# A change to a kernel

A Trainium2 kernel in raw Bass. Each change is traced through the code before it is run; then its result is given, and at the end why.

## The inputs

From the reference program:

~~~python
kernel_name = 'mk_adaln_d2_jaxref_r8_3ce3ea'
~~~

The reference program's inputs, by name, type and shape:

~~~text
L0_attn_x: float32 [16, 256, 128]
L0_attn_Wq: float32 [128, 128]
L0_attn_bq: float32 [128]
L0_attn_Wk: float32 [128, 128]
L0_attn_bk: float32 [128]
L0_attn_Wv: float32 [128, 128]
L0_attn_bv: float32 [128]
L0_attn_Wpos: float32 [128, 128]
L0_attn_Wout: float32 [128, 128]
L0_attn_bout: float32 [128]
L0_attn_u_bias: float32 [16, 8]
L0_attn_v_bias: float32 [16, 8]
L0_attn_ln_gamma: float32 [128]
L0_attn_ln_beta: float32 [128]
L0_ffn_router_w: float32 [8, 128]
L0_ffn_w_gate: float32 [8, 256, 128]
L0_ffn_w_up: float32 [8, 256, 128]
L0_ffn_w_down: float32 [8, 128, 256]
L0_c: float32 [16, 128]
L0_wmod: float32 [128, 768]
L1_attn_wq: float32 [128, 128]
L1_attn_bq: float32 [128]
L1_attn_wk: float32 [128, 128]
L1_attn_bk: float32 [128]
L1_attn_wv: float32 [128, 128]
L1_attn_bv: float32 [128]
L1_attn_wo: float32 [128, 128]
L1_attn_bo: float32 [128]
L1_ffn_w_gate: float32 [352, 128]
L1_ffn_w_up: float32 [352, 128]
L1_ffn_w_down: float32 [128, 352]
L1_c: float32 [16, 128]
L1_wmod: float32 [128, 768]
~~~

## The kernel

This version passes the check below. Parts that the changes do not touch are left out, as marked.

~~~python
import itertools
from contextlib import ExitStack
import numpy as np
import concourse.bass as bass
from concourse import mybir
F32 = mybir.dt.float32
F16 = mybir.dt.float16
I32 = mybir.dt.int32
ALU = mybir.AluOpType
ACT = mybir.ActivationFunctionType
AX_X = mybir.AxisListType.X
B, T, D = 16, 256, 128
H, DH = 16, 8
N = B * T
# ... lines 15 to 19 left out
NPOS = 2 * T - 1
ND = D + H
SCALE = float(DH) ** -0.5
C_POS, C_BD, C_ID, C_OWN, C_TOT = 0, 512, 640, 768, 784
WS = 64.0
VW = DH + 1
BANKS = (0, 4, 2, 6, 1, 5, 3, 7)
NAT_K, NAT_QV, NAT_QU = 0, 2, 4
FIRST = 3
def shape_constants():
    c = np.zeros((128, C_TOT), np.float32)
    pos = np.arange(T, dtype=np.float32)[:, None]
    div = np.exp(np.arange(0, D, 2, dtype=np.float32) * np.float32(-np.log(10000.0) / D))
    ang = (pos * div).astype(np.float32)
    near = np.stack([np.sin(ang), np.cos(ang)], -1).reshape(T, D)
    far = np.stack([np.sin(-ang), np.cos(-ang)], -1).reshape(T, D)
    c[:, C_POS:C_POS + NPOS] = np.concatenate([near[::-1], far[1:]], 0).T
    r = np.arange(128)
    c[:, C_BD:C_BD + 128] = (r[:, None] // DH == r[None, :] // DH)
    c[:, C_ID:C_ID + 128] = np.eye(128)
    own = r[:, None] % 64 // 8
    c[:, C_OWN:C_OWN + 8] = own == np.arange(8)
    c[:, C_OWN + 8:C_OWN + 16] = 7 - own == np.arange(8)
    return c
class Chain:
    def __init__(self, eng, sem):
        self.eng, self.sem, self.n, self.base = eng, sem, 0, 0
    def __call__(self, ins):
        self.n += 1
        ins.then_inc(self.sem, 1)
        self.eng.wait_ge(self.sem, self.base + self.n)
class Later:
    def __init__(self, eng, sem):
        self.eng, self.sem, self.n = eng, sem, 0
# ... lines 54 to 56 left out
    def wait(self):
        self.eng.wait_ge(self.sem, self.n)
def adaln_program(nc, a, out):
    consts = nc.inline_tensor(shape_constants(), name="shape_constants").ap()
    khi_d = nc.dram_tensor("keys_high", [128, N], F16, kind="Internal").ap()
    k4_d = nc.dram_tensor("keys_strips", [H, 4, 3, DH, 1024], F16, kind="Internal").ap()
    qv_d = nc.dram_tensor("queries_position", [H, 2, DH, N], F16, kind="Internal").ap()
    qu_d = nc.dram_tensor("queries_content", [H, 2, DH, N], F16, kind="Internal").ap()
    qvb_d = nc.dram_tensor("queries_position_batched", [128, N], F16, kind="Internal").ap()
    pos_d = nc.dram_tensor("positions_split", [H, 3, DH, 512], F16, kind="Internal").ap()
# ... lines 67 to 71 left out
    def sem(name):
        return outer.enter_context(nc.semaphore(name))
    with outer:
# ... lines 75 to 83 left out
        XX = sb("XX", [128, 4 * N], F16, outer)
        YY = sb("YY", [128, 4 * N], F16, outer)
# ... lines 86 to 88 left out
        XP, XC = ([XX[:, (2 * i + j) * N:(2 * i + j + 1) * N] for j in range(2)] for i in range(2))
        YP, YC = ([YY[:, (2 * i + j) * N // 2:(2 * i + j + 1) * N // 2] for j in range(2)] for i in range(2))
        WGN, WUN, WDN = (YY[:, N * i:N * i + N].bitcast(F32).rearrange("p (k d) -> p k d", k=16) for i in range(3))
# ... lines 92 to 94 left out
        YPD, YCD = ([YY[:, 2 * N + T * (2 * i + j):2 * N + T * (2 * i + j + 1)] for j in range(2)] for i in range(2))
# ... lines 96 to 101 left out
        REG = sb("REG", [128, 12288], F32, at)
# ... lines 103 to 107 left out
        NQB = sb("NQB", [128, N], F16, at)
        PT = sb("PT", [128, 2, 512], F16, at)
        KC = [sb(f"KC{j}", [128, 4, T], F16, at) for j in range(2)]
        TB = [sb(f"TB{j}", [128, 320], F16, at) for j in range(2)]
        TM = [sb(f"TM{j}", [128, 288], F16, at) for j in range(2)]
        KM = [sb(f"KM{j}", [128, T], F16, at) for j in range(2)]
        V = sb("V", [128, B * 2 * H * VW + 32], F32, at)
        MX = [sb(f"MX{j}", [128, 32], F32, at) for j in range(2)]
        OWN = sb("OWN", [128, 16], F16, at)
# ... lines 117 to 121 left out
        NAT = [REG[:, 2048 * j:2048 * j + 2048].bitcast(F16) for j in range(6)]
        OB = [REG[:, 11264 + 512 * j:11264 + 512 * j + 512] for j in range(2)]
        TMP = [REG[:, 10240 + 512 * j:10240 + 512 * j + 512] for j in range(2)]
        VB = V[:, 0:B * 2 * H * VW].rearrange("p (b j h e) -> p b j h e", b=B, j=2, e=VW)
# ... lines 126 to 175 left out
        gate_up = PS[:, 0:4, 0:FF].rearrange("p (u w) f -> p u w f", w=2)
        UNITS = [(2 * m, 2) for m in range(PAIRS - 1)] + [(NT - 2, 1), (NT - 1, 1)]
        U = len(UNITS)
        ff.close()
        ld_con, ld_pos, ld_w, ld_col = (sem(s) for s in ("ld_con", "ld_pos", "ld_w", "ld_col"))
        ld_x = [sem(f"ld_x{q}") for q in range(4)]
# ... lines 182 to 188 stand in the diff
        loop_per = [0]
        pre_ready, gap_ready, l_kkm, f_xt, f_q = (sem(s) for s in ("pre_ready", "gap_ready", "l_kkm", "f_xt", "f_q"))
        pe_prep, prep_done = sem("pe_prep"), sem("prep_done")
        h_ready, t_done, t_evac = sem("h_ready"), sem("t_done"), sem("t_evac")
        var_ready, rstd_ready = sem("var_ready"), sem("rstd_ready")
        proj, high_done, stage, v_mm, v_done = (sem(s) for s in ("proj", "high_done", "stage", "v_mm", "v_done"))
        zeroed = sem("zeroed")
        x_in = [sem(f"x_in{p}") for p in range(2)]
        y_in = [sem(f"y_in{p}") for p in range(2)]
        max_mm, max_done, neg_ready = (sem(s) for s in ("max_mm", "max_done", "neg_ready"))
        neg_in = [sem(f"neg_in{i}") for i in range(2)]
# ... lines 200 to 211 left out
        f_w, f_tr, f_ev, f_gu, f_sg, f_h, f_ht, f_hv, f_y, f_out = (sem(s) for s in (
            "f_w", "f_tr", "f_ev", "f_gu", "f_sg", "f_h", "f_ht", "f_hv", "f_y", "f_out"))
        f_ye, f_yg, x_round, f_xtr, f_wround = (sem(s) for s in ("f_ye", "f_yg", "x_round", "f_xtr", "f_wround"))
        stored = sem("stored")
        y_dense = [sem(f"y_dense{p}") for p in range(2)]
        y_wide = [sem(f"y_wide{p}") for p in range(2)]
# ... lines 218 to 224 stand in the diff
        def projection(c):
            kind, chunk = (1, c) if c < 6 else (0, c - 6) if c < 14 else (1, c - 8) if c < 16 else (2, c - 16)
            return kind, chunk, banks[c if c < 4 else (0, 1, 4, 5, 2, 3)[(c - 4) % 6]]
        def natural(c, part):
            kind, chunk, bank = projection(c)
            to = NAT[2 * kind + part][:, 512 * chunk:512 * chunk + 512]
            if kind == 1:
                return to.rearrange("p (i b) -> p i b", b=B), bank.rearrange("p (b i) -> p i b", b=B)
            return to, bank
        NORMS = ((1, 0), (1, 1), (1, 2), (2, 0), (1, 3), (2, 1), (2, 2), (2, 3))
        def turn(norm, q):
            return NORMS.index((norm, q)) + 1 if norm < 3 else 8 + 4 * (norm - 3) + q + 1
        FEATURES = [("q", c) for c in range(6)] + [("k", u) for u in range(8)] + [("q", 6), ("q", 7)] + [("k", u) for u in range(8, 16)]
        def feature(kind, n):
            return FEATURES.index((kind, n))
# ... lines 240 to 245 stand in the diff
        def bursts(h):
            if h == 0:
                slots = [(k, 1, g) for g, k in enumerate((2, 3, 4, 5, 7, 8, 9, 10))]
            else:
                slots = [(2 * g - 4, h + 1, g) for g in range(2, 8)]
            return [slot for slot in slots + [(12, h + 2, 0), (14, h + 2, 1)] if slot[1] < H]
# ... lines 252 to 256 left out
        def _(sp):
# ... lines 258 to 268 left out
            for i, w in enumerate(("Wq", "Wk", "Wv", "Wpos", "Wout")):
                sp.dma_start(WN[:, i, :], a["L0_attn_" + w]).then_inc(ld_w, 16)
            quarter(3)
            for i, v in enumerate(("bq", "bk", "u_bias", "v_bias", "ln_gamma", "ln_beta")):
                src = a["L0_attn_" + v]
                src = src.rearrange("(p o) -> p o", o=1) if len(src.shape) == 1 else \
                    src.rearrange("h (d o) -> (h d) o", o=1)
                sp.dma_start(COL[:, i:i + 1], src).then_inc(ld_col, 16)
            sp.dma_start(CON[:, :C_BD], consts[:, :C_BD]).then_inc(ld_pos, 16)
            for dst, v in ((BVR, "bv"), (BOUT, "bout")):
                sp.dma_start(dst[:, :], a["L0_attn_" + v].partition_broadcast(128)).then_inc(ld_col, 16)
            def positions(h):
                p = h % 2
                src = pos_d[h]
                window = bass.AP(src.tensor, src.offset, [[64, 4], [512, 3 * DH], [1, 319]])
                sp.dma_start(TB[p][0:96, 0:319], window).then_inc(x_in[p], 16)
            def maximum_positions(h):
                p = h % 2
                src = pos_d[h, 0]
                window = bass.AP(src.tensor, src.offset, [[32, 8], [512, DH], [1, 287]])
                for half in range(2):
                    sp.dma_start(TM[p][64 * half:64 * half + 64, 0:287], window).then_inc(y_in[p], 16)
            def key_operands(h):
                sp.dma_start(KC[h % 2][0:96, :, :].rearrange("p c j -> p (c j)"),
                             k4_d[h].rearrange("w k d x -> (w k d) x")).then_inc(x_in[h % 2], 16)
            def maximum_keys(h):
                sp.dma_start(KM[h % 2][:, :], khi_d[DH * h:DH * h + DH, :].rearrange("d (n j) -> n d j", n=B))\
                    .then_inc(y_in[h % 2], 16)
            def first_position_queries(h, strips):
                p, rows = h % 2, slice(DH * h, DH * h + DH)
                for j in strips:
                    cols = slice(1024 * (3 - j), 1024 * (3 - j) + 1024)
                    for k, part in enumerate(PARTS):
                        to = 24 * j + 8 * k
                        sp.dma_start(XP[p][to:to + 8, cols], NAT[NAT_QV + part][rows, cols]).then_inc(x_in[p], 16)
            def score_queries(h):
                p = h % 2
                both, high = qv_d[h].rearrange("k d x -> (k d) x"), qv_d[h, 0]
                for j in range(4):
                    cols = slice(1024 * (3 - j), 1024 * (3 - j) + 1024)
                    sp.dma_start(XP[p][24 * j:24 * j + 16, cols], both[:, cols]).then_inc(x_in[p], 16)
                    sp.dma_start(XP[p][24 * j + 16:24 * j + 24, cols], high[:, cols]).then_inc(x_in[p], 16)
                both, high = qu_d[h].rearrange("k d x -> (k d) x"), qu_d[h, 0]
                for w in range(4):
                    cols = slice(1024 * w, 1024 * w + 1024)
                    sp.dma_start(XC[p][24 * w:24 * w + 16, cols], both[:, cols]).then_inc(x_in[p], 16)
                    sp.dma_start(XC[p][24 * w + 16:24 * w + 24, cols], high[:, cols]).then_inc(x_in[p], 16)
            sp.wait_ge(prep_done, 4)
            for k, part in enumerate((0, 0, 1)):
                sp.dma_start(pos_d[:, k, :, 0:NPOS], PT[:, part, 0:NPOS]).then_inc(pos_out, 16)
            sp.wait_ge(pos_out, 48)
            def dense_position_queries(h):
                sp.dma_start(YPD[h % 2], qvb_d[DH * h:DH * h + DH, :].rearrange("d (k x) -> k d x", x=T))\
                    .then_inc(y_dense[h % 2] if h else position_dense, 16)
            def dense_content_queries(h):
                sp.dma_start(YCD[h % 2], qu_d[h, 0].rearrange("d (n t) -> n d t", n=B)).then_inc(y_dense[h % 2], 16)
            first = slice(0, FIRST * DH)
# ... lines 326 to 329 left out
            def first_keys(h):
                for k, part in enumerate((0, 0, 1)):
                    sp.dma_start(k4_d[h, :, k].rearrange("w d x -> d w x"),
                                 NAT[NAT_K + part][DH * h:DH * h + DH, :].rearrange("p (w x) -> p w x", w=4)).then_inc(k_first, 16)
            sp.wait_ge(high_done, 14)
            sp.dma_start(khi_d[first, :], NAT[NAT_K][first, :]).then_inc(khi_first, 16)
            sp.wait_ge(stage, 14)
            first_keys(0)
            sp.wait_ge(batched, 8)
            sp.dma_start(qvb_d[first, :], NQB[first, :]).then_inc(qvb_first, 16)
            first_keys(1)
            sp.wait_ge(khi_first, 16)
            maximum_keys(0)
            sp.wait_ge(qvb_first, 16)
            dense_position_queries(0)
            sp.wait_ge(k_first, 16 * 6)
# ... lines 346 to 354 stand in the diff
            dense_position_queries(2)
            dense_content_queries(2)
            first_position_queries(1, range(4))
            sp.wait_ge(max_mm, 8)
            maximum_positions(2)
# ... lines 360 to 370 stand in the diff
                    maximum_keys(h + 2)
                    dense_position_queries(h + 2)
                    dense_content_queries(h + 2)
                if h + 1 < H:
                    sp.wait_ge(st_mm, 8 * h)
                    positions(h + 1)
                    key_operands(h + 1)
                    score_queries(h + 1)
            sp.wait_ge(max_mm, 8 * H)
# ... lines 380 to 384 left out
            for i, w in enumerate(("wq", "wk", "wv", "wo")):
# ... lines 386 to 390 left out
            h, p = H - 1, (H - 1) % 2
            sp.wait_ge(ev_done, H)
            sp.wait_ge(den_in, 16 * (H - 2))
            sp.dma_start(den_d[p].rearrange("(g x) -> g x", g=4), EV[p][DH:128:32, :]).then_inc(t_den_out, 16)
            sp.wait_ge(t_den_out, 16)
            sp.wait_ge(rec_out, 16 * (H - 2))
            sp.dma_start(RC[p][:, :], den_d[p].rearrange("(p x) -> p x", p=128)).then_inc(t_den_in, 16)
            sp.wait_ge(rec_ready, H)
            sp.wait_ge(rec_in, 64 * (H - 2))
            sp.dma_start(rec_d[p].rearrange("(p x) -> p x", p=128), RC[p][:, :]).then_inc(t_rec_out, 16)
            sp.wait_ge(t_rec_out, 16)
            sp.wait_ge(norm_done, H - 2)
# ... lines 403 to 406 left out
            for g in range(4):
                sp.dma_start(R1[DH * h:DH * h + DH, :].rearrange("p (c g x) -> p c g x", c=4, g=4)[:, :, g],
                             EV[p][32 * g:32 * g + DH, :].rearrange("p (c x) -> p c x", c=4)).then_inc(t_num_out, 16)
            sp.wait_ge(zeroed, 9)
            for k, w in enumerate(("gate", "up")):
                src = a["L1_ffn_w_" + w]
                at0 = 384 * k
                sp.dma_start(FN[:, at0:at0 + 256].rearrange("p (c d) -> p c d", c=2),
                             src[0:256, :].rearrange("(c p) d -> p c d", p=128)).then_inc(ld_ff, 16)
                sp.dma_start(FN[0:96, at0 + 256:at0 + 384], src[256:FF, :]).then_inc(ld_ff, 16)
# ... lines 417 to 430 left out
        def _(gp):
# ... lines 432 to 437 left out
            for t in (*XP, *XC):
                gp.memset(t[:, :].bitcast(F32), 0.0).then_inc(zeroed, 1)
            def quarter_root(n, q):
                tiles = slice(8 * q, 8 * q + 8)
                gp.wait_ge(var_ready, turn(n, q))
                gp.tensor_tensor(LN[:, 2, tiles], LN[:, 1, tiles], LN[:, 5, tiles], ALU.pow).then_inc(root_done, 1)
                gp.wait_ge(root_done, turn(n, q))
                gp.tensor_tensor(LN[:, 3, tiles], LN[:, 0, tiles], LN[:, 2, tiles], ALU.mult).then_inc(rstd_ready, 1)
            def residual_bias(bias, gate, x, done):
                gp.tensor_tensor(bias, bias, gate, ALU.mult).then_inc(bias_done, 1)
                gp.wait_ge(bias_done, done)
                for c in range(8):
                    t = x[:, 4 * c:4 * c + 4, :]
                    last = gp.tensor_tensor(t, t, bias.unsqueeze(1).to_broadcast([128, 4, D]), ALU.add)
                last.then_inc(bias_done, 1)
                gp.wait_ge(bias_done, done + 1)
# ... lines 454 to 460 left out
            gp.memset(V[:, :], 1.0).then_inc(ones_set, 1)
            def batched_queries(c):
                chunk = projection(c)[1]
                gp.wait_ge(high_done, c + 1)
                for r in range(2):
                    last = gp.tensor_copy(
                        NQB[:, 2048 * r + 256 * (7 - chunk):2048 * r + 256 * (8 - chunk)].rearrange("p (w c i) -> p w c i", w=2, c=4),
                        NAT[NAT_QV][:, 512 * chunk:512 * chunk + 512].rearrange("p (i c w) -> p w c i", c=4, w=4)[:, 2 * r:2 * r + 2])
                last.then_inc(batched, 1)
# ... lines 470 to 503 stand in the diff
            residual_bias(BOUT[:, :], MOD[0][:, 2, :], R2, 1)
            def sums_to_dram(h):
                gp.wait_ge(ev_done, h + 1)
                gp.dma_start(den_d[h % 2].rearrange("(g x) -> g x", g=4), EV[h % 2][DH:128:32, :]).then_inc(den_out, 16)
                gp.wait_ge(den_out, 16 * (h + 1))
                gp.dma_start(RC[h % 2][:, :], den_d[h % 2].rearrange("(p x) -> p x", p=128)).then_inc(den_in, 16)
            def normalise(h):
# ... lines 511 to 520 left out
                for g in range(4):
                    gp.dma_start(R1[DH * h:DH * h + DH, :].rearrange("p (c g x) -> p c g x", c=4, g=4)[:, :, g],
                                 EV[p][32 * g:32 * g + DH, :].rearrange("p (c x) -> p c x", c=4)).then_inc(num_out, 16)
            for h in range(H - 1):
                sums_to_dram(h)
                normalise(h)
            gp.wait_ge(max_mm, 8 * H)
            gp.memset(FN, 0.0).then_inc(zeroed, 1)
            for q in range(4):
                for c in (2 * q, 2 * q + 1):
                    gp.wait_ge(o_mul, c + 1)
# ... lines 532 to 538 left out
            def add_experts(tc):
                gp.wait_ge(acc_done, 8 * tc + 10)
                gp.tensor_tensor(ACC2[:, :, :], ACC[:, :, :], MOD[0][:, 5, :].unsqueeze(1).to_broadcast([128, 4, D]),
# ... lines 542 to 549 left out
            def gap_exponential(half):
                gap = M1[2][:, 16 * half:16 * half + 16, 0]
                gp.wait_ge(gap_ready, half + 1)
                gp.tensor_tensor(gap, LN[:, 6, 16 * half:16 * half + 16], gap, ALU.pow).then_inc(cmb, 1)
            def low_hidden(tc, k):
                gp.wait_ge(hi_done, 16 * tc + k + 1)
# ... lines 556 to 581 left out
            def linear_residual(c):
                gp.wait_ge(l_mul, c + 1)
# ... lines 584 to 586 left out
            def scale_input(q):
                k = slice(BLOCKS * q, BLOCKS * (q + 1))
                gp.wait_ge(x_round, q + 1)
                gp.tensor_tensor(XQ[:, :, :].rearrange("p n (k s) -> p (n k) s", s=16)[:, k],
                                 QS[0][:, :].rearrange("p (k s) -> p k s", s=16)[:, k],
                                 AM[2][:, k].unsqueeze(2).to_broadcast([128, BLOCKS, 16]), ALU.mult).then_inc(h_ready, 2)
            def scale_hidden(m):
                v, (t, n) = m % 2, UNITS[m]
                blocks = n * FF // 16
                gp.wait_ge(f_round, m + 1)
                q = HQ[v][:, 0:n, :].rearrange("p u (k s) -> p (u k) s", s=16)
                gp.tensor_tensor(q, pair_buffers[v][0][:, 0:blocks],
                                 pair_buffers[v][4][:, 0:blocks].unsqueeze(2).to_broadcast([128, blocks, 16]), ALU.mult).then_inc(f_q, 1)
            def output(m):
# ... lines 601 to 603 left out
                gp.tensor_tensor(y, y, MOD[1][:, 5, :].unsqueeze(1).to_broadcast([128, n, D]), ALU.mult).then_inc(f_yg, 1)
# ... lines 605 to 624 left out
        def _(act):
# ... lines 626 to 629 left out
            def centre_quarter(n, q, src, done):
                act.wait_ge(rstd_ready, turn(n, q))
                for t in range(8 * q, 8 * q + 8):
                    last = A(HN[:, t, :], src[:, t, :], ACT.Identity, bias=LN[:, 3, t:t + 1], scale=LN[:, 2, t:t + 1])
# ... lines 634 to 644 left out
            for q in range(3):
                act.wait_ge(ld_x[q], 128)
                centre_quarter(1, q, R2, centred)
            centre_quarter(2, 0, HN, h_ready)
            act.wait_ge(ld_x[3], 128)
            centre_quarter(1, 3, R2, centred)
# ... lines 651 to 657 left out
            centre_quarter(2, 3, HN, h_ready)
            for c in range(2, 24):
                projected(c)
            def shift_row(n, half):
                act.wait_ge(neg_ready, 2 * n + half + 1)
                row = XC[n % 2][96:97, :].rearrange("p (r m c t a) -> p r c t m a", r=2, m=64, c=2, t=2)
# ... lines 664 to 683 stand in the diff
                    else:
                        to, queries = YC[p][:, T * j:T * j + T], YCD[p]
                    last = A(to, queries, ACT.Copy, scale=CON[:, C_OWN + 8 - 8 * (piece // 8) + j:C_OWN + 9 - 8 * (piece // 8) + j])
                    if piece % 2:
                        last.then_inc(y_wide[p], 1)
            act.wait_ge(high_done, 24)
# ... lines 690 to 698 stand in the diff
                    act.wait_ge(st_mm, 8 * h + u + 1)
# ... lines 700 to 709 stand in the diff
                        widened(h + 2, range((0, 4, 7, 10, 13)[u], (4, 7, 10, 13, 16)[u]))
                    if u in (3, 6) and h + 1 < H:
                        shift_row(h + 1, (u - 3) // 3)
            for c in range(12):
                act.wait_ge(m_tr, c + 1)
                w, k4 = c // 4, slice(4 * (c % 4), 4 * (c % 4) + 4)
# ... lines 716 to 719 left out
            act.wait_ge(num_out, 64 * (H - 1))
# ... lines 721 to 725 left out
            def centre_tiles(n, dst, tiles):
                act.wait_ge(rstd_ready, turn(n, tiles[0] // 8))
                for t in tiles:
                    last = A(dst[:, t, :], R2[:, t, :], ACT.Identity, bias=LN[:, 3, t:t + 1], scale=LN[:, 2, t:t + 1])
                    if t % 4 == 3:
                        last.then_inc(centred, 1)
# ... lines 732 to 738 left out
            def feed_weights(part):
                act.wait_ge(f_tr, part + 1)
                if part == 0:
# ... lines 742 to 745 left out
            def high_hidden(tc, k):
                act.wait_ge(hb_done, 16 * tc + k + 3)
                act.wait_ge(y_mm, 8 * tc + k // 2 + 1)
                A(HH[k % 4][:, 0, :], HB[k % 2][:, :], ACT.Copy).then_inc(hi_done, 1)
# ... lines 750 to 771 left out
            for tc in range(8):
                for k in range(16):
                    act.wait_ge(gu_mm, 16 * tc + k + 1)
                    act.wait_ge(hb_done, 16 * tc + k + 1)
# ... lines 776 to 809 left out
            for c in range(8):
                act.wait_ge(l_tr, c + 1)
                A(R1_bi[:, 4 * (c % 4):4 * (c % 4) + 4, 128 * (c // 4):128 * (c // 4) + 128],
                  banks[6 + c % 2].rearrange("p (b i) -> p b i", b=4), ACT.Copy).then_inc(l_ev, 1)
# ... lines 814 to 861 left out
        def _(pe):
# ... lines 863 to 886 left out
            def project(c):
                kind, chunk, bank = projection(c)
                if c in (4, 5):
                    pe.wait_ge(stage, c - 3)
                elif c >= 8:
                    pe.wait_ge(stage, c - 5)
# ... lines 893 to 915 left out
            for c in range(8):
                if c in (2, 3):
                    pe.wait_ge(stage, 20)
                elif c in (4, 5):
                    pe.wait_ge(v_done, c - 3)
                elif c >= 6:
                    pe.wait_ge(stage, 24)
# ... lines 923 to 928 left out
            def maximum_scores(h, g):
                p, n, bank = h % 2, 8 * h + g, maximum_banks(h, g)
                if g == 0:
                    pe.wait_ge(y_in[p], Y_LOADS * (h // 2 + 1))
                    pe.wait_ge(y_wide[p], 8 * (h // 2 + 1))
# ... lines 934 to 937 left out
                yp = YP[p][:, :].rearrange("p (m a) -> p a m", a=32)
                yc = YC[p][:, :].rearrange("p (m a) -> p a m", a=32)
                for i in range(2):
                    tiles = [(slice(64 * r, 64 * r + 64), 16 * c + 2 * g + i, banks[bank + r][64 * c:64 * c + 64, T * i:T * i + T])
                             for r in range(2) for c in range(2)]
                    for rows, a, o in tiles:
                        mm(o, yp[rows, a], TM[p][rows, 31 - a:31 - a + T], start=True, stop=False)
                    for rows, a, o in tiles:
                        last = mm(o, yc[rows, a], KM[p][rows, :], start=False, stop=True)
                last.then_inc(max_mm, 1)
            def scores(h, k):
                p, g = h % 2, 8 * h + k // 2
                jt, bank = k // 8, BANKS[k % 8]
                if k == 0:
                    pe.wait_ge(x_in[p], X_FIRST[p] + X_LOADS * (h // 2))
                    pe.wait_ge(neg_in[0], 64 * (h + 1))
# ... lines 954 to 960 stand in the diff
                    pe.wait_ge(neg_in[1], 64 * (h + 1))
                if k % 2 == 0 and g >= 2:
                    pe.wait_ge(exp_done, g - 1)
                o = ST[g % 2][:, k % 2, :]
                o_pos = o.rearrange("p (b s a) -> p a s b", s=4, a=8)
                xp = XP[p][:, :].rearrange("p (s a b) -> p a s b", s=4, b=B)
# ... lines 967 to 970 left out
                xc = XC[p][:, :].rearrange("p (w c s k a) -> p c k w s a", w=4, c=4, s=4, k=8)
# ... lines 972 to 977 left out
            def context_part(h, jt, half):
                if half == 0:
# ... lines 980 to 985 left out
                for b in range(8 * half, 8 * half + 8):
                    c, g = b // 4, b % 4
                    v0 = ((b * 2 + jt) * H + h) * VW
                    last = mm(PV[32 * g:32 * g + 32, c, :].rearrange("p (q x) -> p q x", q=8), V[:, v0:v0 + 32], p[:, b],
                              start=(jt == 0 and c % 2 == 0), stop=(jt == 1), skip_group_check=True)
                if half:
# ... lines 992 to 994 left out
            for h in range(H):
# ... lines 996 to 1006 left out
            context_part(H - 1, 1, 0)
            context_part(H - 1, 1, 1)
            pe.wait_ge(ld_moe, 64)
            pe.wait_ge(max_done, 8 * H)
            for c in range(12):
                if c >= 2:
                    pe.wait_ge(w_low, c - 1)
                src = (WGN, WUN, WDN)[c // 4]
                for j in range(4):
                    last = tr(banks[4 + c % 2][:, 128 * j:128 * j + 128], src[:, 4 * (c % 4) + j, :], ident)
                last.then_inc(m_tr, 1)
            pe.wait_ge(w_low, 11)
            tr(banks[4][:, 0:E], RN[:, :], ident[0:E, 0:E]).then_inc(m_tr, 1)
            for c in range(8):
                pe.wait_ge(o_in, c + 1)
                if c >= 2:
                    pe.wait_ge(o_mul, c - 1)
# ... lines 1024 to 1027 left out
            def expert_transposes(c):
                pe.wait_ge(h_ready, 8 + c + 1)
                if c >= 2:
                    pe.wait_ge(x_high, c - 1)
# ... lines 1032 to 1045 left out
            def feed_transposes(part):
                pe.wait_ge(f_w, part + 1)
                if part == 0:
# ... lines 1049 to 1060 left out
            def logits(half):
                pe.wait_ge(x_high, 4 * half + 4)
                for n in range(16):
                    cols = slice(2048 * half + 128 * n, 2048 * half + 128 * n + 128)
                    o = banks[4 + 2 * half][:, 2 * E * n:2 * E * n + 2 * E]
                    mm(o, XH[:, 0, cols], RT2[:, :, :], start=(n == 0), stop=False, skip_group_check=True)
                    last = mm(o[:, 0:E], XH[:, 1, cols], RT2[:, 0, :], start=False, stop=True, skip_group_check=True)
# ... lines 1068 to 1072 left out
            def experts_up(tc, k):
                pe.wait_ge(hb_done, 16 * tc + k + 1)
# ... lines 1075 to 1103 left out
            pe.wait_ge(w_low, 13)
# ... lines 1105 to 1160 left out
            def turn_attention(c):
                pe.wait_ge(l_ndd, c + 1)
                if c >= 2:
                    pe.wait_ge(l_ev, c - 1)
                for j in range(4):
                    last = tr(banks[6 + c % 2][:, 128 * j:128 * j + 128], CT[c % 2][:, 128 * j:128 * j + 128], ident)
                last.then_inc(l_tr, 1)
# ... lines 1168 to 1176 left out
            def output_products(c):
                pe.wait_ge(l_ev, 4 * (c // 4) + 4)
                if c >= 2:
                    pe.wait_ge(l_mul, c - 1)
# ... lines 1181 to 1229 left out
            pe.wait_ge(l_mul, 8)
# ... lines 1231 to 1244 left out
        def _(ve):
            TT, TS, STT = nc.vector.tensor_tensor, nc.vector.tensor_scalar, nc.vector.scalar_tensor_tensor
            step = Chain(ve, dve)
            ve.sem_inc(hb_done, 2)
            ve.sem_inc(acc_done, 2)
            def statistics(src, tiles):
                for n in range(tiles.start, tiles.stop):
                    last = nc.vector.bn_stats(STAT[:, n, :], src[:, n, :])
# ... lines 1253 to 1263 left out
            def quarter_statistics(q, done, count):
                tiles = slice(8 * q, 8 * q + 8)
                ve.wait_ge(done, count)
# ... lines 1267 to 1290 left out
            def quarter_modulated(order, q, dst, scale, shift, ready=h_ready):
                for c in (2 * q, 2 * q + 1):
                    t = dst[:, 4 * c:4 * c + 4, :]
                    ve.wait_ge(centred, 8 * order + c + 1)
                    norm(TT(t, t, scale.unsqueeze(1).to_broadcast([128, 4, D]), ALU.mult))
                    yield
                for c in (2 * q, 2 * q + 1):
                    t = dst[:, 4 * c:4 * c + 4, :]
                    norm.wait()
                    TT(t, t, shift.unsqueeze(1).to_broadcast([128, 4, D]), ALU.add).then_inc(ready, 1)
                    yield
            def quantised(x, m, s, am, chain, done):
                inv = am[1].unsqueeze(2).to_broadcast(list(x.shape))
# ... lines 1304 to 1323 left out
            def feed_weights():
                ve.wait_ge(ld_ff, 80)
                for part, (lo, nb) in enumerate(((0, 48), (768, FF // 16))):
                    w = FN[:, lo:lo + 16 * nb].rearrange("p (k s) -> p k s", s=16)
                    t = [b[:, 0:16 * nb].rearrange("p (k s) -> p k s", s=16) for b in (WS0, WS1)]
                    if part:
                        ve.wait_ge(f_w, part)
                    yield from quantised(w, t[0], t[1], [v[:, 0:nb] for v in WAM], norm, f_wround)
                    ve.wait_ge(f_wround, part + 1)
                    TT(w, t[0], WAM[2][:, 0:nb].unsqueeze(2).to_broadcast([128, nb, 16]), ALU.mult).then_inc(f_w, 1)
                    yield
            def input_statistics(q):
                ve.wait_ge(ld_x[q], 128)
                statistics(R2, slice(8 * q, 8 * q + 8))
            def modulated(q):
                scale, shift = (MOD[0][:, m, :].unsqueeze(1).to_broadcast([128, 4, D]) for m in (1, 0))
                for c in (2 * q, 2 * q + 1):
                    t = HN[:, 4 * c:4 * c + 4, :]
                    ve.wait_ge(centred, c + 1)
# ... lines 1343 to 1363 left out
            step(nc.vector.tensor_copy(OWN[:, :], CON[:, C_OWN:C_OWN + 16]))
            ve.wait_ge(act_s, 2)
            for l in range(2):
                last = nc.vector.tensor_copy(CTR[:, l, 16:128].rearrange("p (r b) -> p r b", b=16),
                                             CTR[:, l, 0:16].unsqueeze(1).to_broadcast([128, 7, 16]))
# ... lines 1369 to 1374 left out
            statistics(HN, slice(0, 8))
# ... lines 1376 to 1378 left out
            statistics(HN, slice(8, 16))
# ... lines 1380 to 1391 left out
            for q in (2, 3):
                modulated(q)
                statistics(HN, slice(8 * q, 8 * q + 8))
# ... lines 1395 to 1398 left out
            def low_parts(c):
# ... lines 1400 to 1402 left out
                STT(low, product, VEC3[:, kind:kind + 1], natural(c, 0)[0],
                    ALU.add, ALU.subtract).then_inc(stage, 1)
            def values(c):
                ve.wait_ge(v_mm, c + 1)
                TT(VB[:, 2 * c:2 * c + 2, :, :, 0:DH], value_bank(c).rearrange("p (b j h e) -> p b j h e", b=2, j=2, e=DH),
                   BVR[:, :].rearrange("p (h e) -> p h e", e=DH).unsqueeze(1).unsqueeze(1).to_broadcast([128, 2, 2, H, DH]),
# ... lines 1409 to 1421 left out
            def maximum(h, g):
                bank = maximum_banks(h, g)
                ve.wait_ge(max_mm, 8 * h + g + 1)
# ... lines 1425 to 1427 left out
            def negate(h, half):
                ve.wait_ge(max_done, 8 * h + 4 * half + 4)
                if h:
                    ve.wait_ge(neg_in[half], 64 * h)
                TS(NEG[half][:, :].rearrange("p (r a) -> p r a", r=2),
                   MX[h % 2][:, :].rearrange("p (r a) -> p r a", r=2)[:, :, 8 * half:8 * half + 8],
                   -1.0, None, ALU.mult).then_inc(neg_ready, 1)
            def evacuate_context(h):
                ve.wait_ge(pv_mm, 2 * h + 2)
# ... lines 1437 to 1443 stand in the diff
                nc.vector.reciprocal(RC[h % 2][:, :], RC[h % 2][:, :]).then_inc(rec_ready, 1)
            def widened(piece):
                if piece == 0:
                    ve.wait_ge(position_dense, 16)
                elif piece == 4:
                    ve.wait_ge(y_dense[0], Y_FIRST[0])
                j = 2 * (piece % 4)
                if piece < 4:
                    to = YP[0][:, :].rearrange("p (n s a) -> p s n a", n=8, s=8)[:, j:j + 2]
                    queries = YPD[0].rearrange("p (n a) -> p n a", n=8).unsqueeze(1).to_broadcast([128, 2, 8, 32])
                    own = OWN[:, 8 + j:10 + j].unsqueeze(2).unsqueeze(3).to_broadcast([128, 2, 8, 32])
                else:
                    to = YC[0][:, :].rearrange("p (n t) -> p n t", n=8)[:, j:j + 2]
                    queries = YCD[0].unsqueeze(1).to_broadcast([128, 2, T])
                    own = OWN[:, j:j + 2].unsqueeze(2).to_broadcast([128, 2, T])
                TT(to, queries, own, ALU.mult).then_inc(y_wide[0], 1)
# ... lines 1460 to 1463 left out
            ve.wait_ge(ones_set, 1)
            values(0)
            values(1)
            widened(0)
            widened(1)
            values(2)
            values(3)
            for piece in range(2, 8):
                widened(piece)
# ... lines 1473 to 1479 left out
            for h in range(H):
                for k in range(16):
                    if h == 0 and k == 6:
                        gates(0)
                        ve.sem_inc(mod_ready, 1)
# ... lines 1485 to 1493 left out
            def weights_low(chunks):
                for c in chunks:
                    ve.wait_ge(m_ev, c + 1)
                    w, k4 = c // 4, slice(4 * (c % 4), 4 * (c % 4) + 4)
                    t = banks[4 + c % 2][:, :].rearrange("p (w i) -> p w i", w=4)
                    STT(W2[w][:, 1, k4, :], t, WS, W2[w][:, 0, k4, :], ALU.mult, ALU.subtract).then_inc(w_low, 1)
            p_end = (H - 1) % 2
            evacuate_context(H - 1)
# ... lines 1502 to 1509 left out
            STT(RT2[:, 1, :], banks[4][:, 0:E], WS, RT2[:, 0, :], ALU.mult, ALU.subtract).then_inc(w_low, 1)
            def gate_projection(c, bank, gate, tmp, product, added):
                if c >= 2:
                    ve.wait_ge(added, c - 1)
                TT(tmp.rearrange("p (n d) -> p n d", n=4), bank.rearrange("p (n d) -> p n d", n=4),
                   gate.unsqueeze(1).to_broadcast([128, 4, D]), ALU.mult).then_inc(product, 1)
            def attention_gate(c):
                ve.wait_ge(o_mm, c + 1)
                gate_projection(c, banks[2 + c % 2], MOD[0][:, 2, :], TMP[c % 2], o_mul, o_add)
            def expert_low(c):
                cols = slice(512 * c, 512 * c + 512)
                ve.wait_ge(t_evac, 4 + c + 1)
                TT(XH[:, 1, cols], banks[6 + c % 2], XH[:, 0, cols], ALU.subtract).then_inc(x_high, 1)
            gate = Later(ve, gate_dve)
            def gating(half):
                tiles = slice(16 * half, 16 * half + 16)
# ... lines 1526 to 1528 left out
                lg = banks[4 + 2 * half][:, 0:256].rearrange("p (n s e) -> p s n e", s=2, e=E)
                if half == 0:
                    ve.wait_ge(pool, E)
                ve.wait_ge(lg_mm, half + 1)
# ... lines 1533 to 1537 left out
                for onehot, best, place in ((l1, top, rank), (l3, gap, rank2)):
# ... lines 1539 to 1544 left out
                    gate(TT(onehot, l0, best.to_broadcast(wide), ALU.is_ge))
# ... lines 1546 to 1553 left out
                    gate(TT(onehot, l2, place.to_broadcast(wide), ALU.is_equal))
# ... lines 1555 to 1562 left out
                ve.wait_ge(cmb, half + 1)
# ... lines 1564 to 1570 left out
                gate(TT(l1, l1, total.to_broadcast(wide), ALU.mult))
                yield
                gate.wait()
                gate(TT(l3, l3, gap.to_broadcast(wide), ALU.mult))
# ... lines 1575 to 1607 left out
            def beside(tc, k):
                if tc == 0:
                    if k < 4:
                        for _ in range(3 if k < 3 else 2):
                            next(first_gating)
                    if k in (4, 5):
                        for _ in range(9 - k):
                            next(first_gating)
                    elif 6 <= k < 10:
                        next(third_norm)
                    elif k >= 12:
                        next(fourth_norm)
# ... lines 1620 to 1623 left out
                elif tc == 1 and k >= 6 or tc == 3 and k >= 10:
                    next(weights)
                elif tc == 2:
                    next(second_gating)
                if tc == 3 and k < 4:
                    next(second_gating)
                if tc in (2, 4, 6) and k >= 10:
                    next(next_statistics[tc // 2 - 1])
                elif tc in (3, 5, 7) and 6 <= k < 10:
                    next(next_norm[(tc - 3) // 2])
# ... lines 1634 to 1647 left out
            def hidden_product(tc, k):
# ... lines 1649 to 1651 left out
                STT(HB[k % 2][:, :], banks[2 + k % 2], 1.0 / WS, SG[k % 2][:, :], ALU.mult, ALU.mult).then_inc(hb_done, 1)
            def low_hidden(tc, k):
                ve.wait_ge(hi_done, 16 * tc + k + 1)
# ... lines 1655 to 1674 left out
            def feature_map(dst, e, r, done):
                STT(dst, e, 1.0, r, ALU.min, ALU.add).then_inc(done, 1)
# ... lines 1677 to 1681 left out
            def keys_values(u):
                ve.wait_ge(l_kv, u + 1)
                kv = banks[2 + u % 2].rearrange("p (t s d) -> p t s d", t=2, s=2)
                b, jt = slice(2 * (u % 8), 2 * (u % 8) + 2), u // 8
                for s, dst in enumerate((KN[:, b, jt, :], VN[:, b, jt, 0:128])):
                    TT(dst, kv[:, :, s, :], BKV[:, 128 * s:128 * s + 128].unsqueeze(1).to_broadcast([128, 2, 128]),
# ... lines 1688 to 1693 left out
            def masked_products(b):
                ve.wait_ge(l_kkm, b + 1)
                TT(KVM[:, b, 0:D], banks[4 + b % 2][:, 0:128], blockdiag, ALU.mult).then_inc(l_kkd, 1)
                TS(KVM[:, b, D:], blockdiag[:, 0:D:DH], banks[4 + b % 2][:, 128:129], None, ALU.mult).then_inc(l_kkd, 1)
# ... lines 1698 to 1720 left out
            def quotients(c):
# ... lines 1722 to 1726 left out
                if c >= 2:
                    ve.wait_ge(l_tr, c - 1)
                step(TS(z, nd[:, :, :, D:], 1e-6, None, ALU.add))
                step(nc.vector.reciprocal(z, z))
                TT(CT[c % 2][:, :].rearrange("p (b j h e) -> p b j h e", b=2, j=2, e=DH),
                   nd[:, :, :, 0:D].rearrange("p b j (h e) -> p b j h e", e=DH),
                   z.unsqueeze(4).to_broadcast([128, 2, 2, H, DH]), ALU.mult).then_inc(l_ndd, 1)
            def linear_gate(c):
                ve.wait_ge(l_o, c + 1)
                gate_projection(c, banks[4 + c % 2], MOD[1][:, 2, :], EX[c % 2][:, :], l_mul, l_od)
# ... lines 1737 to 1742 left out
            def feed_input(q):
                k = slice(BLOCKS * q, BLOCKS * (q + 1))
# ... lines 1745 to 1748 left out
            def hidden(m):
# ... lines 1750 to 1759 left out
                yield from quantised(HQ[v][:, 0:n, :].rearrange("p u (k s) -> p (u k) s", s=16), *buffers[0:2], buffers[2:],
                                     hidden_step, f_round)
# ... lines 1762 to 1799 left out
~~~

## The check

Each version is built for the chip and then run in the instruction-level simulator with its race detector on. The run must end, and the outputs must be finite and agree with the reference within bounds. A version can fail by a data race, a semaphore race, a deadlock, NaN or inf, wrong values, a read of memory that it has not written, or a refusal by the build. The simulator fills memory that was never written with NaN and refuses most reads of bytes that still belong to an earlier tile. The race detector takes semaphore waits and drains, with what follows from them, as order. Queue order serves between TensorE's matmuls and transposes, except in the row-tile case below; on another engine it does not order a compute instruction's write after an earlier compute instruction's read, whatever the distance. It also counts as data races, when nothing orders them, two engines on one PSUM bank and 32-partition quadrant, reads included; two matmuls from different row tiles of one tiling mode into one bank and quadrant; and two Pool instructions in which different Q7 cores both read or both write the same 16 partitions, the cores being counted from each operand's start partition. A wait on an engine's compute instruction covers its earlier compute instructions. Most reads of SBUF or PSUM bytes last written under another tensor's name are refused, padding included.

## Change 1, to the kernel above

~~~diff
--- before.py
+++ after.py
@@ -182,7 +182,7 @@
         ld_c = sem("ld_c")
         ld_mod = [sem(f"ld_mod{l}") for l in range(2)]
         dve, pool, act_s, pe_s = sem("dve_step"), sem("pool_step"), sem("act_step"), sem("pe_step")
-        khi_first, k_first, khi_out, k_out, qvb_out, qv_out, qu_out, pos_out, ones_set, w_low, hb_done, hi_done, x_high, f_round, l_tr, l_ev, root_done, centred, scale_done, mod_ready, bias_done, o_mul, l_mul = (sem(s) for s in ("khi_first", "k_first", "khi_out", "k_out", "qvb_out", "qv_out", "qu_out", "pos_out", "ones_set", "w_low", "hb_done", "hi_done", "x_high", "f_round", "l_tr", "l_ev", "root_done", "centred", "scale_done", "mod_ready", "bias_done", "o_mul", "l_mul"))
+        khi_first, k_first, pos_out, ones_set, w_low, hb_done, hi_done, x_high, f_round, l_tr, l_ev, root_done, centred, scale_done, mod_ready, bias_done, o_mul, l_mul = (sem(s) for s in ("khi_first", "k_first", "pos_out", "ones_set", "w_low", "hb_done", "hi_done", "x_high", "f_round", "l_tr", "l_ev", "root_done", "centred", "scale_done", "mod_ready", "bias_done", "o_mul", "l_mul"))
         weights_ready, cmbt, acc_free, moe_added, loop_dve = (sem(s) for s in (
             "weights_ready", "cmbt", "acc_free", "moe_added", "loop_dve"))
         h_even, h_odd, gate_dve, norm_dve, lg_read = (sem(s) for s in ("h_even", "h_odd", "gate_dve", "norm_dve", "lg_read"))
@@ -218,7 +218,8 @@
         qvb_first, qu_first = sem("qvb_first"), sem("qu_first")
         l_feat, stored_last = sem("l_feat"), sem("stored_last")
         t_evac_dve, batched, position_dense = (sem(s) for s in ("t_evac_dve", "batched", "position_dense"))
-        content_first = [sem(f"content_first{h}") for h in range(2)]
+        content_first = sem("content_first")
+        bulk_out = [sem(f"bulk_out{j}") for j in range(2)]
         block = outer.enter_context(nc.Block())
         x_tok = a["L0_attn_x"].rearrange("b (n l) d -> l b n d", l=IL)
         out_tok = out.rearrange("b (n l) d -> l b n d", l=IL)
@@ -240,6 +241,10 @@
         PARTS = (0, 1, 0)
         X_FIRST, X_LOADS = (16 * (12 + 12 + 2), 16 * (12 + 2)), 16 * (8 + 8 + 2)
         Y_LOADS, Y_DENSE, Y_FIRST = 16 * 3, 16 * 2, (16, 16 * 2)
+        BULK_K, BULK_QV, BULK_QU, BULK_ALL = 13, 21, 29, 33
+        def bulk_landed(eng, count):
+            eng.wait_ge(bulk_out[0], 16 * ((count + 1) // 2))
+            eng.wait_ge(bulk_out[1], 16 * (count // 2))
         def batch_pair(chunk):
             b = 8 * (chunk % 2) + chunk // 2
             return slice(b, b + 5, 4)
@@ -346,9 +351,9 @@
             key_operands(0)
             sp.wait_ge(qu_first, 16)
             dense_content_queries(0)
-            first_position_queries(0, range(4))
             dense_position_queries(1)
             dense_content_queries(1)
+            first_position_queries(0, range(4))
             maximum_keys(1)
             key_operands(1)
             sp.wait_ge(y_wide[0], 8)
@@ -360,11 +365,7 @@
             maximum_keys(2)
             for h in range(1, H):
                 if h == 1:
-                    sp.wait_ge(khi_out, 16)
-                    sp.wait_ge(k_out, 16 * 12)
-                    sp.wait_ge(qvb_out, 16)
-                    sp.wait_ge(qv_out, 32)
-                    sp.wait_ge(qu_out, 32)
+                    bulk_landed(sp, BULK_ALL)
                 if h + 2 < H:
                     sp.wait_ge(max_mm, 8 * h + 8)
                     maximum_positions(h + 2)
@@ -470,34 +471,33 @@
             for c in (*range(6), 14, 15):
                 batched_queries(c)
             rest = slice(FIRST * DH, 128)
+            rest, strips = slice(FIRST * DH, 128), [slice(1024 * w, 1024 * w + 1024) for w in range(4)]
+            count = itertools.count()
+            def bulk(dst, src):
+                n = next(count)
+                if n >= 2:
+                    gp.wait_ge(bulk_out[n % 2], 16 * (n // 2))
+                gp.dma_start(dst, src).then_inc(bulk_out[n % 2], 16)
             gp.wait_ge(stage, 14)
-            gp.dma_start(khi_d[rest, :], NAT[NAT_K][rest, :]).then_inc(khi_out, 16)
+            bulk(khi_d[rest, :], NAT[NAT_K][rest, :])
             for k, part in enumerate((0, 0, 1)):
                 for w in range(4):
-                    gp.dma_start(k4_d[2:H, w, k], NAT[NAT_K + part][2 * DH:128, 1024 * w:1024 * w + 1024]).then_inc(k_out, 16)
-            gp.wait_ge(y_dense[1], Y_FIRST[1])
-            for j in range(0, 8, 2):
-                own = OWN[:, 8 + j:10 + j].unsqueeze(2).unsqueeze(3).to_broadcast([128, 2, 8, 32])
-                gp.tensor_tensor(YP[1][:, :].rearrange("p (n s a) -> p s n a", n=8, s=8)[:, j:j + 2],
-                                 YPD[1].rearrange("p (n a) -> p n a", n=8).unsqueeze(1).to_broadcast([128, 2, 8, 32]), own, ALU.mult)                    .then_inc(y_wide[1], 1)
-            for j in range(0, 8, 2):
-                gp.tensor_tensor(YC[1][:, :].rearrange("p (n t) -> p n t", n=8)[:, j:j + 2],
-                                 YCD[1].unsqueeze(1).to_broadcast([128, 2, T]),
-                                 OWN[:, j:j + 2].unsqueeze(2).to_broadcast([128, 2, T]), ALU.mult).then_inc(y_wide[1], 1)
-            gp.wait_ge(x_in[0], X_FIRST[0])
-            gp.wait_ge(neg_in[0], 64)
+                    bulk(k4_d[2:H, w, k], NAT[NAT_K + part][2 * DH:128, strips[w]])
+            gp.wait_ge(stage, 16)
             for part in range(2):
-                gp.dma_start(qv_d[2:H, part], NAT[NAT_QV + part][2 * DH:128, :]).then_inc(qv_out, 16)
-            def first_content_queries(h):
-                for w in range(4):
-                    for k, part in enumerate(PARTS):
-                        to = 24 * w + 8 * k
-                        gp.dma_start(XC[h][to:to + 8, 1024 * w:1024 * w + 1024],
-                                     NAT[NAT_QU + part][DH * h:DH * h + DH, 1024 * w:1024 * w + 1024]).then_inc(content_first[h], 16)
-            first_content_queries(1)
+                for cols in strips:
+                    bulk(qv_d[2:H, part, :, cols], NAT[NAT_QV + part][2 * DH:128, cols])
+            gp.wait_ge(stage, 24)
+            for w in range(4):
+                for k, part in enumerate(PARTS):
+                    to = 24 * w + 8 * k
+                    gp.dma_start(XC[1][to:to + 8, strips[w]], NAT[NAT_QU + part][DH:2 * DH, strips[w]]).then_inc(content_first, 16)
             for part, h in ((0, FIRST), (1, 2)):
-                gp.dma_start(qu_d[h:H, part], NAT[NAT_QU + part][DH * h:128, :]).then_inc(qu_out, 16)
-            gp.dma_start(qvb_d[rest, :], NQB[rest, :]).then_inc(qvb_out, 16)
+                for cols in strips:
+                    bulk(qu_d[h:H, part, :, cols], NAT[NAT_QU + part][DH * h:128, cols])
+            gp.wait_ge(batched, 8)
+            for cols in strips:
+                bulk(qvb_d[rest, cols], NQB[rest, cols])
             gp.wait_ge(mod_ready, 1)
             gp.wait_ge(h_ready, 8)
             gp.wait_ge(ld_col, 128)
@@ -664,20 +664,14 @@
                 for r in range(2):
                     for c in range(2):
                         act.dma_start(row[:, r, c, half], NEG[half][64 * c:64 * c + 64, 8 * r:8 * r + 8]).then_inc(neg_in[half], 16)
-            def first_content_queries(h):
-                p, rows = h % 2, slice(DH * h, DH * h + DH)
-                for w in range(4):
-                    for k, part in enumerate(PARTS):
-                        to = 24 * w + 8 * k
-                        act.dma_start(XC[p][to:to + 8, 1024 * w:1024 * w + 1024],
-                                      NAT[NAT_QU + part][rows, 1024 * w:1024 * w + 1024]).then_inc(x_in[p], 16)
             def widened(h, pieces):
                 p = h % 2
                 for piece in pieces:
                     j = piece % 8
                     if piece == 0:
                         act.wait_ge(y_dense[p], Y_FIRST[p] + Y_DENSE * (h // 2))
-                        act.wait_ge(max_mm, 8 * (h - 1))
+                        if h >= 2:
+                            act.wait_ge(max_mm, 8 * (h - 1))
                     if piece < 8:
                         to, queries = YP[p][:, :].rearrange("p (n s a) -> p s n a", n=8, s=8)[:, j], \
                             YPD[p].rearrange("p (n a) -> p n a", n=8)
@@ -690,9 +684,14 @@
             act.dma_start(qu_d[0:FIRST, 0], NAT[NAT_QU][0:FIRST * DH, :]).then_inc(qu_first, 16)
             act.wait_ge(zeroed, 8)
             act.wait_ge(stage, 24)
-            first_content_queries(0)
-            shift_row(0, 0)
-            shift_row(0, 1)
+            for w in range(4):
+                for k, part in enumerate(PARTS):
+                    to = 24 * w + 8 * k
+                    act.dma_start(XC[0][to:to + 8, 1024 * w:1024 * w + 1024],
+                                  NAT[NAT_QU + part][0:DH, 1024 * w:1024 * w + 1024]).then_inc(x_in[0], 16)
+            for half in range(2):
+                widened(1, range(8 * half, 8 * half + 8))
+                shift_row(0, half)
             for h in range(H):
                 for u in range(8):
                     jt, up = u // 4, u % 4
@@ -700,10 +699,9 @@
                     if up == 0 and h:
                         act.wait_ge(pv_mm, 2 * h + jt - 1)
                     elif u == 0:
-                        act.wait_ge(khi_out, 16)
-                        act.wait_ge(k_out, 16 * 12)
+                        bulk_landed(act, BULK_K)
                     elif u == 4:
-                        act.wait_ge(qv_out, 32)
+                        bulk_landed(act, BULK_QV)
                         act.wait_ge(x_in[1], X_FIRST[1])
                     A(P[jt][:, 1024 * up:1024 * up + 1024].rearrange("p (k x) -> p k x", k=2), ST[u % 2], ACT.Exp).then_inc(exp_done, 1)
                     if u < 5 and h + 2 < H:
@@ -954,7 +952,7 @@
                     if h == 0:
                         pe.wait_ge(v_done, 6)
                     elif h == 1:
-                        pe.wait_ge(content_first[1], 16 * 12)
+                        pe.wait_ge(content_first, 16 * 12)
                 elif h == 0 and k == 2:
                     pe.wait_ge(max_done, 8)
                 elif k == 4:
@@ -1437,7 +1435,7 @@
                 if h >= 2:
                     ve.wait_ge(num_out, 64 * (h - 1))
                 elif h == 0:
-                    ve.wait_ge(qu_out, 32)
+                    bulk_landed(ve, BULK_QU)
                 nc.vector.tensor_copy(EV[h % 2].rearrange("p (c x) -> p c x", c=4), PV).then_inc(ev_done, 1)
             def inverse_sums(h):
                 ve.wait_ge(den_in, 16 * (h + 1))
~~~

### Trace

1. Hunks in order.
- Semaphores: `khi_out`, `k_out`, `qvb_out`, `qv_out`, `qu_out` go.
- `content_first` becomes one semaphore, and `bulk_out[0..1]` is new.
- Constants 13, 21, 29, 33 and `bulk_landed` are new.
- SP: `first_position_queries(0)` moves behind the dense loads of head 1. The five waits at `h == 1` become `bulk_landed(sp, BULK_ALL)`.
- Pool: every bulk store goes through `bulk`. The widening of head 1 (YP[1], YC[1]) and the waits on `x_in[0]` and `neg_in[0]` go. Waits on `stage` 16 and 24 and on `batched` come in. qv, qu and qvb stores are cut into four strips.
- ACT: `widened(1, ...)` stands beside `shift_row(0, half)`, the XC[0] loads are inlined, the `max_mm` wait holds only for `h >= 2`, and the P guards use `bulk_landed`.
- PE waits `content_first`. VE waits `bulk_landed(ve, BULK_QU)`.

2. Do the counts match? khi is n=0, and k4 is 3*4=12 stores, n=1..12, total 13. qv is 2*4, n=13..20, total 21. qu is 2*4, n=21..28, total 29. qvb is 4, n=29..32, total 33. For 13 the waits are 16*7=112 (n=0,2,..,12) and 16*6=96 (n=1,..,11). For 29 they are 240 (15 even) and 224 (14 odd). For 33 they are 272 and 256. All are exact.

3. Can a different increment meet a `bulk_out` wait? `gp.wait_ge(bulk_out[n % 2], 16 * (n // 2))`: n=2 waits 16 after n=0; n=3 waits 16 on the other semaphore after n=1; n=17 waits 128 after eight odd stores 1..15; n=32 waits 256 after sixteen even ones. At most one DMA per semaphore is in flight, which is what the Trainium skill's DMA page asks for when it warns about two DMAs in flight on one semaphore. No partial increments mix here.

4. Are the stored sources ready? Projections c=6..13 are kind 0, so `stage` 14 covers all of K. c=14,15 are queries 6 and 7, so `stage` 16 covers QV. c=16..23 are kind 2, so `stage` 24 covers QU. `low_parts` subtracts `natural(c, 0)[0]`, so it follows the high part too. NQB is written by Pool's copies, and `gp.wait_ge(batched, 8)` precedes its strips: six plus two chunks make 8. The sources hold.

5. Shapes: `qv_d[2:H, part, :, cols]` is [14, 8, 1024] against NAT [112, 1024], the same form as the `k4_d[2:H, w, k]` store. `qvb_d[rest, cols]` is [104, 1024] on both sides. For qu, part 0 starts at head 3 and part 1 at head 2. ACT's `qu_d[0:FIRST, 0]` holds head 2 part 0, so `score_queries(2)` finds both parts. Each DRAM region that is read is covered once.

6. XC[1] is now loaded without the `x_in[0]` wait, which had carried ACT's `zeroed` wait. Is the Pool memset of XC[1] still ordered before these DMAs? The memsets stand ahead of the definition of `quarter_root`, so every `rstd_ready` increment comes from a later Pool instruction. ACT waits `rstd_ready` before centring, the features come out of that chain, and Pool waits `stage` 24. A wait on a compute instruction covers its engine's earlier compute ones, so the memset is finished. The row `XC[1][96:97]` is disjoint from rows 0..95 of the loads.

7. `content_first` takes twelve increments of 16. PE waits 192 at head 1, k=0, which is the whole sum. `x_in[0]` still gets 1+1+12 from SP and 12 from ACT, 416 = `X_FIRST[0]`. `x_in[1]` gets 14 loads, 224.

8. The new ACT widening of head 1: piece 0 waits `y_dense[1]` at 32+0, and the two dense loads of head 1 give 32. Could dense loads of head 3 reach it early? They follow `max_mm` 16, which needs PE's `y_wide[1]` 8, which comes after this ACT wait. So they cannot. Increments occur at pieces 1,3,..,15, eight in all, equal to the four plus four removed.

9. Values: for piece j<8 the scale column is `C_OWN + 8 + j`, the column that Pool took from `OWN[:, 8 + j]`. For pieces 8..15 it is `C_OWN + j`, matching `OWN[:, j]`. The output view for piece 0 is [128, 8, 32], and the input is YPD[1] as [128, 8, 32]. For piece 8 both are [128, 256]. Scale is a [128,1] F32 pointer, legal on ACT. PE reads identity from CON before any transposed input reaches ACT; the exact `ld_con` wait is left out.

10. Are YP[1] and YC[1] free for ACT? YP[1] is YY 2048..4095, YC[1] is 6144..8191, and YPD/YCD begin at 8192, so input and output are disjoint. Lines naming other views of YY are left out. The new write comes after `zeroed` 8, `stage` 24 and `y_dense[1]`; Pool's removed write came after `stage` 14 and `y_dense[1]`. Later dense writes to YPD[1] wait for `max_mm` 16, behind the ACT reads.

11. Deadlock through ACT? ACT issues the `qu_first` DMA before waiting on `stage` 24. SP then passes `qu_first` and issues the dense content load of head 0 and the dense loads of head 1, with no shown wait on ACT's `neg_in`. `shift_row(0, 0)` waits `neg_ready` 1, fed by head 0's maxima, which need `y_wide[0]` from VE. Head 1's maxima start at k=2 in `bursts(0)`, after `y_wide[1]` can be reached. Pool's chain waits only on its own DMAs, `stage` and `batched`. No cycle appears.

12. SP's reorder: the dense loads of head 1 need `qvb_first` and `qu_first`, both waited earlier. `first_position_queries(0)` reads low QV parts; `qu_first` follows `high_done` 24, and `project(23)` waits `stage` 18, so `stage` 16 is implied. The memset of XP precedes Pool's `batched` increments, waited by SP.

13. Reuse of NAT: ACT's first P write waits for 13 stores, so K reads by Pool are over; SP's K reads finish through `k_first` and `x_in[0]` via PE. At u=4, 21 stores and `x_in[1]` 224 are waited. VE waits 29 before EV[0]. The Pool reads of NAT QU for XC[1] are not in those 29. Does anything close them? PE waits `content_first` at `scores(1, 0)`, and `evacuate_context(0)` waits `pv_mm` 2. The PE loop that interleaves them is left out, but neither version's `qu` wait counted `content_first`, and that PE wait stands at the same place in both, so the path is unaltered.

14. Does later Pool work lose an order with the removed `x_in[0]` and `neg_in[0]` waits? `residual_bias` writes R2 after `h_ready` 8, which follows all centring reads of R2, and after `mod_ready` 1. `sums_to_dram(0)` waits `ev_done`. Both stay ordered. `itertools` is imported; the doubled `rest` is harmless.

15. Weighing: no fault was found. The riskiest access is Pool's earlier XC[1] load over the memset, closed by `gp.wait_ge(stage, 24)` through `rstd_ready`; next comes ACT's write of YP[1], closed by the `y_dense[1]` wait and `stage` 24. The residue of doubt is in unseen YY aliases and the unseen PE loop. The forecast is a pass.

Verdict before the run: it passes the check (chance of passing: 85 in 100).

### Result

The version passed the check. It also gave the right result on a Trainium2 chip.

## Why change 1 passed

A near version failed with a data race:

~~~text
RaceCondition: Single-core race (core 0)
READ(NQB) without proper synchronization with prior op WRITE(NQB) which is Pool instruction #39, but this READ is only synchronized with Pool instructions through #29. The current op is SDMA packets on SWDGE queue 0 (qPoolDynamic) engines 0,1,2,3,4,5,6,7,8,9,10,11,12,13,14 (#41 on engine 0).
Prior Instruction I-690 :  PL TensorCopy wait:S[high_done]>=5 out=[dt.float16@NQB_set+768:[[4096, 128], [1, 256]]] in=[dt.float16@REG_set+10240:[[24576, 128], [1, 2], [4, 4], [16, 32]]] 
[cut]
~~~

From that version to this one:

~~~diff
--- before.py
+++ after.py
@@ -496,4 +496,5 @@
                 for cols in strips:
                     bulk(qu_d[h:H, part, :, cols], NAT[NAT_QU + part][DH * h:128, cols])
+            gp.wait_ge(batched, 8)
             for cols in strips:
                 bulk(qvb_d[rest, cols], NQB[rest, cols])
~~~

The easiest place to break is the Pool engine reading back its own work by DMA. `batched_queries` fills `NQB` with Pool copies, and `bulk(qvb_d[rest, cols], NQB[rest, cols])` reads it later on the same engine. The other waits in that path, `stage` 14, 16 and 24 and the waits in `bulk`, do not name those copies.

In the near version the line `gp.wait_ge(batched, 8)` is absent. The message names the pair: a read of `NQB` by packets of the SWDGE queue against Pool instruction #39, a copy that waits `high_done` >= 5 and writes at offset 768. That is chunk 4, r=0, since 256*(7-4)=768. The read was synchronized only through #29, so issue order on Pool did not count.

In this version `last.then_inc(batched, 1)` fires once for each of `(*range(6), 14, 15)`, eight times. The wait for 8 therefore needs all of them, and a wait on the second copy of a chunk covers the first.

The rule comes from the message; the GPSIMD page agrees, saying that completion gates what waits on the semaphore and does not hold back the next Pool instruction. The near version's chip run is not run.

The trace in hindsight. Step 4 decided it: it quotes `gp.wait_ge(batched, 8)` and counts "six plus two chunks make 8", the very line that the near version lacks. It does not say that Pool's own order would be insufficient, and step 15 ranks the XC[1] load and ACT's YP[1] write above this access. The simulator's pass settles the doubts about the early XC[1] load, the aliases of YY (step 10) and the PE interleaving (step 13), as the checker sees them. Step 9 on `ld_con`, step 10 and step 13 rested on left-out lines.

To carry over. When Pool stores are regrouped and their waits rewritten, check for each Pool DMA that reads a buffer written by Pool's own compute instructions that a wait on those writers' semaphore with the full count, or another wait that covers those writers, or an explicit drain, stands before it.
